# A change to a kernel

A Trainium2 kernel in raw Bass. Each change is traced through the code before it is run; then its result is given, and at the end why.

## The inputs

From the reference program:

~~~python
kernel_name = 'mk_prb_d2_jaxref_r4_c7d531'
~~~

The reference program's inputs, by name, type and shape:

~~~text
L0_attn_hidden_states: float32 [4, 1024, 256]
L0_attn_alpha: float32 [1, 1, 256]
L0_attn_fc_w: float32 [256, 256]
L0_attn_fc_b: float32 [256]
L0_attn_fc_r_w: float32 [256, 256]
L0_attn_fc_r_b: float32 [256]
L0_attn_fc_i_w: float32 [256, 256]
L0_attn_fc_i_b: float32 [256]
L0_attn_fc_gate_w: float32 [256, 256]
L0_attn_fc_gate_b: float32 [256]
L0_attn_norm_w: float32 [256]
L0_attn_norm2_w: float32 [256]
L0_attn_mlp_gate_w: float32 [768, 256]
L0_attn_mlp_gate_b: float32 [768]
L0_attn_mlp_fc_w: float32 [768, 256]
L0_attn_mlp_fc_b: float32 [768]
L0_attn_out_w: float32 [256, 768]
L0_attn_out_b: float32 [256]
L0_ffn_fast_b: float32 [16, 16]
L0_ffn_w_fc: float32 [1024, 256]
L0_ffn_w_proj: float32 [256, 1024]
L0_ffn_u: float32 [1024, 16]
L0_ffn_v: float32 [16, 256]
L0_ffn_gate: float32 []
L1_attn_norm_w: float32 [256]
L1_attn_skip_w: float32 [512, 256]
L1_attn_in_w: float32 [512, 256]
L1_attn_conv_w: float32 [512, 4]
L1_attn_conv_b: float32 [512]
L1_attn_wd1: float32 [64, 512]
L1_attn_wd2: float32 [512, 64]
L1_attn_wd2_b: float32 [512]
L1_attn_wB: float32 [16, 512]
L1_attn_wC: float32 [16, 512]
L1_attn_A_log: float32 [512, 16]
L1_attn_W_D: float32 [512]
L1_attn_out_w: float32 [256, 512]
L1_ffn_gate_w: float32 [256, 8]
L1_ffn_gate_b: float32 [8]
L1_ffn_w1: float32 [8, 256, 2048]
L1_ffn_b1: float32 [8, 2048]
L1_ffn_w2: float32 [8, 1024, 256]
L1_ffn_b2: float32 [8, 256]
~~~

## The kernel

This version passes the check below. Parts that the changes do not touch are left out, as marked.

~~~python
import math
from contextlib import ExitStack
import concourse.bass as bass
from concourse import mybir
P = 128
F32 = mybir.dt.float32
F32R = mybir.dt.float32r
BF16 = mybir.dt.bfloat16
I32 = mybir.dt.int32
U32 = mybir.dt.uint32
ALU = mybir.AluOpType
ACT = mybir.ActivationFunctionType
AX_X = mybir.AxisListType.X
NTOK = 4096
SEQ = 1024
D = 256
KD = D // P
T = 512
NCH = NTOK // T
CPS = SEQ // T
SUB = T // P
MLP = 768
KM = MLP // P
HID = 1024
KH = HID // P
# ... lines 26 to 29 left out
BANKS = 8
# ... lines 31 to 42 left out
NE = 8
TOPK = 2
FF = 1024
KF = FF // P
NJ = NTOK // P
NPICK = TOPK * NJ
# ... lines 49 to 53 left out
EXT = 4
REC = D + EXT
FMS = 4
def layer0(nc, dram):
    for name, shape in (("rec", (NSLOT, REC)), ("ext", (P, NJ, EXT))):
        dram[name] = nc.dram_tensor("scratch_" + name, shape, F32, kind="Internal").ap()
# ... lines 60 to 66 left out
    with ExitStack() as ctx:
        def sb(name, shape, dt=F32):
            return ctx.enter_context(nc.sbuf_tensor(name, shape, dt))
        def sem(name):
            return ctx.enter_context(nc.semaphore(name))
        bank = [ctx.enter_context(nc.psum_tensor(f"bank{i}", [P, T], F32)) for i in range(BANKS)]
# ... lines 73 to 78 left out
        brow = sb("brow", [P, D])
# ... lines 80 to 92 left out
        sp = sb("sp", [P, 3, KD])
# ... lines 94 to 100 left out
        xn1 = sb("xn1", [P, SUB, D])
# ... lines 102 to 135 left out
        drained = [sem(f"drained{i}") for i in range(BANKS)]
# ... lines 137 to 151 left out
        s_ln = sem("s_ln")
# ... lines 153 to 168 left out
        def wait_filled(eng, g, c):
            b, i = place[g]
            eng.wait_ge(filled[b], c * uses + (uses + i + 1))
        def wait_drained(eng, g, c):
            b, i = place[g]
            eng.wait_ge(drained[b], c * uses + (uses + i + 1))
# ... lines 175 to 291 left out
            def decay(c):
                for k in range(KD):
                    wait_drained(act, f"R{k}", c)
                    if k == 0:
                        act.wait_ge(s_scan, (c + 1) * KD + KD)
                    act.activation(aT[:, k], rT[:, k], ACT.Exp, scale=ca[:, k:k + 1]).then_inc(s_a, 1)
# ... lines 298 to 346 left out
            def step(ins, then_wait=True):
                ins.then_inc(s_prep, 1)
                n[0] += 1
                if then_wait:
                    dve.wait_ge(s_prep, n[0])
# ... lines 352 to 495 left out
        def _(pe):
# ... lines 497 to 503 left out
            for a in range(2):
                for k in range(KD):
                    last = mm(bank[1 + a][:], inv_d[:], wabs[:, k, a], start=(k == 0), stop=(k == KD - 1))
            last.then_inc(p_prep, 1)
            wabs = abs_j.rearrange("p k (a n) -> p (k a) n", a=2)
            for k in range(KH):
                last = mm(bank[3][:, 0:D], inv_h[:], wabs[:, k], start=(k == 0), stop=(k == KH - 1))
            last.then_inc(p_prep, 1)
            pe.wait_ge(s_prep, LOWZ_STEP)
            for k in range(KD):
                for a in range(2):
                    last = mm(bank[4 + 2 * k + a][:], low_z[:, k * P:(k + 1) * P], low_u[:, a * T:(a + 1) * T],
# ... lines 516 to 519 left out
            first = order.index("XT0")
# ... lines 521 to 525 left out
            def product(g, w, cols, rhs, nk, c, ready=None):
# ... lines 527 to 532 left out
                for k in range(nk):
                    if ready is not None:
                        ready(1, k)
                    last = mm(ps(g)[:], w[0][:, k, cols], rhs[1][:, k], start=False, stop=(k == nk - 1))
                inc_filled(last, g)
            def turn(g, src, k, c):
                wait_bank(pe, g, c)
                for s in range(SUB):
                    last = pe.transpose(ps(g)[:, s * P:(s + 1) * P], src[:, s, k * P:(k + 1) * P], ident[:])
# ... lines 542 to 563 left out
            with pe.Fori(0, NCH) as c:
# ... lines 565 to 571 left out
                for m in range(KH):
                    if m == FMS:
                        wait_bank(pe, "MS", c)
                        for k in range(KD):
                            pe.wait_ge(s_sq, c * KD + (k + 1))
                            last = mm(ps("MS")[:], inv_d[:], sq[:, k], start=(k == 0), stop=(k == KD - 1))
# ... lines 578 to 585 left out
                for j in range(2):
                    wait_bank(pe, f"O{j}", c)
                    for s in (2 * j, 2 * j + 1):
                        cols = slice(s * P, (s + 1) * P)
# ... lines 590 to 597 left out
                        for m in range(KM):
                            if s == 0:
                                wait_drained(pe, f"MF{m}", c)
                            last = mm(out, mT[:, m, cols], w_o[:, m], start=False, stop=(s % 2 == 1 and m == KM - 1),
# ... lines 602 to 610 left out
                for s in range(SUB):
                    for k in range(KD):
                        if s == 0:
                            wait_drained(pe, f"N{k}", c)
                        last = mm(ps("L")[:, s * 8:(s + 1) * 8], xn1T[:, k, s * P:(s + 1) * P], gw[:, k],
# ... lines 616 to 619 left out
E_IN = 512
KE = E_IN // P
NST = 16
DR = 64
TAPS = 4
PAD = TAPS - 1
# ... lines 626 to 628 left out
for _name, _n in (("norm_w", KD), ("conv_w", KE * TAPS), ("conv_b", KE), ("dt_b", KE), ("A_log", KE * NST),
                  ("W_D", KE)):
# ... lines 631 to 633 left out
def mamba(nc, dram):
    HALF = KE // 2
    NB = 5
    NA = 4
    NG = 4
    NU = 2 * NST
# ... lines 640 to 646 stand in the diff
        p = q - 1 if g[0] == "O" else q + 2 if g[:2] == "IN" else q + 1
# ... lines 648 to 653 stand in the diff
    with ExitStack() as ctx:
        def sb(name, shape, dt=F32):
            return ctx.enter_context(nc.sbuf_tensor("m_" + name, shape, dt))
        def sem(name):
            return ctx.enter_context(nc.semaphore("m_" + name))
        y = ctx.enter_context(nc.psum_tensor("m_y", [P, HALF, T], F32))
        da = [ctx.enter_context(nc.psum_tensor(f"m_da{i}", [P, T], F32)) for i in range(NA)]
        cb = ctx.enter_context(nc.psum_tensor("m_cb", [P, T], F32))
        rb = ctx.enter_context(nc.psum_tensor("m_rb", [P, T], F32))
        dram["held"] = ExitStack()
        first = dram["held"].enter_context(nc.sbuf_tensor("m_first", [P, KE * (PAD + 2 * T) + 2 * KD * E_IN], F32))
        w_first = dram["held"].enter_context(nc.semaphore("m_w_first"))
        dram["first"], dram["w_first"] = first, w_first
        xpad = first[:, 0:KE * (PAD + 2 * T)].rearrange("p (e t) -> p e t", e=KE)
        w_si = first[:, KE * (PAD + 2 * T):].rearrange("p (k n) -> p k n", k=KD)
# ... lines 669 to 671 left out
        w_dt = sb("w_dt", [DR, E_IN])
# ... lines 673 to 677 left out
        xr = sb("xr", [P, KD, T])
        xres = xr[:].rearrange("p k t -> p (k t)").rearrange("p (s d) -> p s d", d=D)
        spare = sb("spare", [P, 4, KE, T])
        cv, ez, w, lw = spare[:, 1], spare[:, 1], spare[:, 2], spare[:, 3]
        y1 = [[spare[:, 0, 0:HALF], spare[:, 0, HALF:KE]], [sb("y1", [P, HALF, T])[:]] * 2]
        bcr = spare[DR:DR + 2 * NST, 1, KE - 1]
        pk = spare[:, 2:4]
        xs = [sb(f"xs{h}", [P, KE, T]) for h in range(2)]
        sk = [sb(f"sk{h}", [P, KE, T]) for h in range(2)]
        dl = [sb(f"dl{h}", [P, KE, T]) for h in range(2)]
        ux = [sb(f"ux{h}", [P, KE, T]) for h in range(2)]
        drb = sb("drb", [DR + 2 * NST, T])
        dr = drb[0:DR]
        brow = drb[DR:DR + 2 * NST]
        bc3 = [sb(f"bc3{h}", [3 * 2 * NST, T], BF16) for h in range(2)]
        bc2 = spare[DR:DR + 2 * NST, 1, KE - 2].bitcast(BF16)[:, 0:T]
        diag = sb("diag", [P, KE, P])
        bb = sb("bb", [P, 2, NG, T])
        work = sb("work", [P, NB + 4, HALF, T])
        bx, hc = work[:, 0:NB], work[:, NB:NB + 4]
        rows = sb("rows", [P, 2, REC])
        hh = sb("hh", [P, 2, HALF, T])
        mo = sb("mo", [P, 2, D])
# ... lines 701 to 706 stand in the diff
            n = math.prod(shape[1:])
            at = used[0]
            used[0] += n
            assert used[0] <= plan.shape[1]
            flat = plan[0:shape[0], at:at + n]
            if dt is not F32:
# ... lines 713 to 715 left out
        lg, m8, i8 = part([P, NJ, NE]), part([P, NJ, 8]), part([P, NJ, 8], U32)
        pick, oh, wts, ex = part([P, TOPK, NJ]), part([P, NPICK, NE]), part([P, TOPK, NJ]), part([P, 3, NJ])
        upper, ones, io_e, io_m, io_t = part([P, P]), part([P, P]), part([P, NE]), part([P, TMAX]), part([1, NT])
        tot, incl, cmp = part([P, NE, NPICK]), part([P, NE, NPICK]), part([P, NE, TMAX])
        nt, tend, base, dstf = part([P, NE]), part([P, NE]), part([P, NE]), part([P, NPICK])
        before, cmpt, texf, tex = part([P, NPICK, NE]), part([1, NT, NE]), part([1, NT]), part([1, NT], I32)
        ext = part([P, NJ, EXT])
# ... lines 723 to 728 stand in the diff
        b_in = [sem(f"b_in{i}") for i in range(2)]
        rows_in, picks_out = [sem(f"rows_in{i}") for i in range(2)], [sem(f"picks_out{i}") for i in range(2)]
        s_id, s_sel, s_pad, s_prep, s_A = sem("s_id"), sem("s_sel"), sem("s_pad"), sem("s_prep"), sem("s_A")
        filled, drained = sem("filled"), sem("drained")
        s_xp, s_pk, s_sum, s_cv, s_silu = sem("s_xp"), sem("s_pk"), sem("s_sum"), sem("s_cv"), sem("s_silu")
        s_row, s_ez, s_ln, s_wm, s_c, s_lw, s_dl, s_ux = (sem("s_row"), sem("s_ez"), sem("s_ln"), sem("s_wm"), sem("s_c"),
# ... lines 735 to 737 left out
        s_y1, s_diag, s_hi, s_res, s_mid, s_low = (sem("s_y1"), sem("s_diag"), sem("s_hi"), sem("s_res"), sem("s_mid"),
                                                   sem("s_low"))
        block = ctx.enter_context(nc.Block())
        def wait_filled(eng, g, p):
            eng.wait_ge(filled, turn[g, p] + 1)
        def wait_drained(eng, g, p):
            eng.wait_ge(drained, turn[g, p] + 1)
        def conv_w(e, k):
            at = V1["conv_w"] + e * TAPS + k
            return vec[:, at:at + 1]
        def column(name, e):
            return vec[:, V1[name] + e:V1[name] + e + 1]
        def region(p, e):
            at = PAD + (p % 2) * T
            return xpad[:, e, at:at + T]
        w_loads = [(w_x[:, :, 0:DR], dram["w_x"][:, :, 2 * NST:2 * NST + DR]),
                   (w_x[:, :, DR:DR + 2 * NST], dram["w_x"][:, :, 0:2 * NST]), (w_dt[:], dram["w_dt"]),
                   (w_out[:], dram["w_out"])]
        @block.sync
        def _(sp):
            sp.dma_start(lg, dram["logits"]).then_inc(lg_in, 16)
            sp.dma_start(vec[:], dram["vec1"]).then_inc(vec_in, 16)
            sp.dma_start(w_si, dram["w_si"]).then_inc(w_si_in, 16)
# ... lines 761 to 771 stand in the diff
                wait_filled(sp, "SK3", p - 1)
                sp.dma_start(xr[:], dram["xrT"][p * P:(p + 1) * P]).then_inc(xr_in, 16)
            def load_res(p):
                if p + 2 < NCH:
                    wait_filled(sp, "SK3", p + 2)
                if p > 0:
                    wait_filled(sp, "O1", p - 1)
                sp.dma_start(xres, dram["x1p"][p * T:(p + 1) * T, :].rearrange("(s p) d -> p s d", p=P)).then_inc(res_in, 16)
            def store_b(p):
                sp.wait_ge(s_row, p + 1)
                sp.dma_start(bT[p], brow[0:NST]).then_inc(b_out, 16)
            def load_b(G):
                p, j = G // 8, G % 4
                if p >= NCH:
                    return
                if G % 8 == 0:
                    sp.wait_ge(b_out, 16 * (p + 1))
                if G >= 2:
                    sp.wait_ge(s_bx, (G - 1) * NG)
                src = bT[p:p + 1, j * NG:(j + 1) * NG, :].to_broadcast([P, NG, T])
                sp.dma_start(bb[:, G % 2], src).then_inc(b_in[G % 2], 16)
            def store_rows(p, j):
# ... lines 794 to 815 stand in the diff
                load_b(8 * q + 2)
                load_b(8 * q + 3)
                more_rows(32 * q + 0)
                if q > 0:
                    load_res(q - 1)
                load_b(8 * q + 4)
# ... lines 822 to 824 left out
                if q + 2 < NCH:
                    if q > 0:
                        wait_filled(sp, "O1", q - 1)
                    load_xr(q + 2)
# ... lines 829 to 848 left out
            at = T + NTOK - T
            sp.dma_start(dram["mo"][at:at + 2 * P, :].rearrange("(s p) d -> p s d", p=P), mo[:]).then_inc(mo_out, 16)
            wait_drained(sp, "O1", NCH - 1)
            at = T + NTOK - 2 * P
            sp.dma_start(dram["mo"][at:at + 2 * P, :].rearrange("(s p) d -> p s d", p=P), mo2).then_inc(mo_out, 16)
            sp.wait_ge(mo_out, 32 * NCH)
        @block.gpsimd
        def _(pool):
            identity(pool, ident, s_id)
            pool.memset(sel[:], 0.0).then_inc(s_sel, 1)
            for k in range(3):
                pool.wait_ge(s_sel, k + 1)
                pool.affine_select(out=sel[:], in_=sel[:], compare_op=ALU.not_equal, fill=1.0, base=-(2 * NST * k + NST),
                                   pattern=[[-1, NST]], channel_multiplier=1).then_inc(s_sel, 1)
            pool.memset(xpad[:, :, 0:PAD], 0.0).then_inc(s_pad, 1)
            pool.memset(ones, 1.0).then_inc(s_c0, 1)
            pool.wait_ge(s_c0, 1)
            pool.affine_select(out=upper, in_=ones, compare_op=ALU.is_gt, fill=0.0, base=0, pattern=[[1, P]],
                               channel_multiplier=-1).then_inc(s_c0, 1)
            pool.iota(io_e, pattern=[[1, NE]], base=0, channel_multiplier=0,
                      allow_small_or_imprecise_dtypes=True).then_inc(s_c0, 1)
# ... lines 870 to 875 stand in the diff
                taps = pk[:, e % 2]
                pool.wait_ge(s_pk, (p * KE + e + 1) * TAPS)
                pool.tensor_tensor(taps[:, 0:2], taps[:, 0:2], taps[:, 2:4], ALU.add).then_inc(s_sum, 1)
                pool.wait_ge(s_sum, p * KE + e + 1)
                pool.tensor_tensor(cv[:, e], taps[:, 0], taps[:, 1], ALU.add).then_inc(s_cv, 1)
            def alone(q, n):
# ... lines 882 to 888 stand in the diff
            def times_x(p, j):
                cols = slice(HALF * j, HALF * (j + 1))
                pool.wait_ge(s_dl, 2 * p + j + 1)
                pool.wait_ge(s_silu, 2 * p + 1)
                pool.tensor_tensor(ux[p % 2][:, cols], dl[p % 2][:, cols], xs[p % 2][:, cols], ALU.mult).then_inc(s_ux, 1)
            def extra(q, n):
                p = q + 1
                if n == 2 and q >= 1:
                    times_x(q, 1)
                if p >= NCH or p < 0:
                    return
                if n in (1, 4, 7, 10):
                    conv(p, n // 3)
                if n == 17:
                    pool.wait_ge(s_row, p + 1)
                    pool.wait_ge(s_hi, p + 1)
                    alone(q, n)
                    pool.tensor_tensor(bcr, brow, bc3[p % 2][DR:DR + 2 * NST], ALU.subtract).then_inc(s_res, 1)
                    pool.wait_ge(s_res, p + 1)
                if n == 21:
                    pool.wait_ge(s_mid, 2 * p + 2)
                    alone(q, n)
                    pool.tensor_tensor(bc3[p % 2][0:2 * NST], bcr, bc2, ALU.subtract).then_inc(s_low, 1)
                    pool.wait_ge(s_low, p + 1)
                if p == 0:
                    return
                if n in (24, 29):
                    j = (n - 24) // 5
                    cols = slice(HALF * j, HALF * (j + 1))
                    pool.wait_ge(s_wm, 4 * p + 2 * j + 2)
                    pool.tensor_tensor(w[:, cols], ez[:, cols], w[:, cols], ALU.subtract).then_inc(s_c, 1)
                if n in (26, 30):
                    j = (n - 26) // 4
                    cols = slice(HALF * j, HALF * (j + 1))
                    pool.wait_ge(s_c, 2 * p + j + 1)
                    pool.wait_ge(s_ln, p + 1)
                    pool.tensor_tensor(lw[:, cols], lw[:, cols], w[:, cols], ALU.add).then_inc(s_lw, 1)
                if n in (27, 31):
                    j = (n - 27) // 4
                    cols = slice(HALF * j, HALF * (j + 1))
                    pool.wait_ge(s_lw, 2 * p + j + 1)
                    pool.tensor_tensor(dl[p % 2][:, cols], lw[:, cols], dl[p % 2][:, cols], ALU.add).then_inc(s_dl, 1)
                if n == 28:
                    times_x(p, 0)
            def inputs(u):
                q, n = u // NU, u % NU
                if n % NST == 0:
                    pool.wait_ge(s_ux, 2 * q + n // NST + 1)
# ... lines 937 to 942 stand in the diff
                slot = bb[:, (u // NG) % 2, n % NG:n % NG + 1]
                pool.tensor_tensor(bx[:, u % NB], ux[q % 2][:, cols], slot.to_broadcast([P, HALF, T]), ALU.mult).then_inc(s_bx, 1)
            for n in range(NU):
                extra(-1, n)
# ... lines 947 to 969 stand in the diff
            act.activation(A[:], vec[:, V1["A_log"]:V1["A_log"] + KE * NST], ACT.Exp).then_inc(s_prep, 1)
            act.wait_ge(s_id, 2)
            for e in range(KE):
                act.activation(diag[:, e], ident[:], ACT.Copy, scale=column("W_D", e)).then_inc(s_diag, 1)
            def take_in(p, e):
                wait_filled(act, f"IN{e}", p)
                act.activation(region(p, e), rb[:], ACT.Copy).then_inc(drained, 1)
            def taps(p, e, half):
                wait_drained(act, f"IN{e}", p)
                if p >= 1:
                    act.wait_ge(s_dl, 2 * p)
                if p * KE + e >= 2:
                    act.wait_ge(s_cv, p * KE + e - 1)
                at = (p % 2) * T
                for k in (0, 1) if half == 0 else (2,):
                    act.activation(pk[:, e % 2, k], xpad[:, e, at + k:at + k + T], ACT.Copy, scale=conv_w(e, k)).then_inc(s_pk, 1)
                if half == 1:
                    act.activation(pk[:, e % 2, PAD], region(p, e), ACT.Identity, scale=conv_w(e, PAD),
                                   bias=column("conv_b", e)).then_inc(s_pk, 1)
            def take_skip(p, e):
                wait_filled(act, f"SK{e}", p)
                if p >= 2:
                    act.wait_ge(s_y1, 2 * (p - 1))
                act.activation(sk[p % 2][:, e], rb[:], ACT.Copy).then_inc(drained, 1)
            def silu(p):
                act.wait_ge(s_cv, (p + 1) * KE)
                wait_drained(act, "SK3", p)
                act.activation(xs[p % 2][:], cv, ACT.Silu).then_inc(s_silu, 1)
                act.activation(sk[p % 2][:], sk[p % 2][:], ACT.Silu).then_inc(s_silu, 1)
            def take_rows(p):
                wait_filled(act, "BD", p)
                if p >= 1:
                    act.wait_ge(b_out, 16 * p)
                    act.wait_ge(s_low, p)
                if p >= 2:
                    act.wait_ge(s_cb, (p - 1) * NU)
                act.activation(brow, rb[DR:DR + 2 * NST], ACT.Copy).then_inc(s_row, 1)
                act.activation(bc3[p % 2][DR:DR + 2 * NST, :], rb[DR:DR + 2 * NST], ACT.Copy).then_inc(s_hi, 1)
                act.activation(dr, rb[0:DR], ACT.Copy).then_inc(drained, 1)
            def take_rest(p):
                act.wait_ge(s_res, p + 1)
                act.activation(bc2, bcr, ACT.Copy).then_inc(s_mid, 1)
                act.wait_ge(s_mid, 2 * p + 1)
                act.activation(bc3[p % 2][2 * NST:4 * NST, :], bc2, ACT.Copy).then_inc(s_mid, 1)
            def take_step(p, e):
                wait_filled(act, f"DT{e}", p)
                if e == HALF:
                    act.wait_ge(s_low, p + 1)
                if p >= 2:
                    act.wait_ge(s_exp, (p - 1) * NU * HALF)
# ... lines 1020 to 1026 left out
            def extra(q, n):
                p, p2 = q + 1, q + 2
                if 0 <= p2 < NCH:
                    if n in (26, 28, 30):
                        take_in(p2, (n - 26) // 2)
                if 0 <= p < NCH:
                    if n == 0:
                        take_in(p, 3)
                    if n < 12 and n % 3 < 2:
                        taps(p, n // 3, n % 3)
                    if n in (2, 4, 6, 8):
                        take_skip(p, (n - 2) // 2)
                if q > 0 and n in (10, 12):
                    take_out(q - 1, (n - 10) // 2)
                if 0 <= p < NCH:
                    if n == 12:
                        silu(p)
                    if n == 16:
                        take_rows(p)
                    if n == 18:
                        take_rest(p)
                    if n in (18, 20, 22, 24):
                        take_step(p, (n - 18) // 2)
                    if n in (21, 25):
                        half = (n - 21) // 4
                        wait_drained(act, f"DT{2 * half + 1}", p)
                        both = ez[:, HALF * half:HALF * (half + 1)]
                        act.activation(both, both, ACT.Exp, scale=-1.0).then_inc(s_ez, 1)
                    if n == 25:
                        act.wait_ge(s_ez, 2 * p + 2)
                        act.activation(lw, ez, ACT.Ln, bias=1.0).then_inc(s_ln, 1)
                    if n in (22, 26):
                        half = (n - 22) // 4
                        both = slice(HALF * half, HALF * (half + 1))
                        act.wait_ge(s_ez, 2 * p + half + 1)
                        act.activation(w[:, both], ez[:, both], ACT.Identity, bias=1.0).then_inc(s_wm, 1)
                    if n in (23, 27):
                        half = (n - 23) // 4
                        both = slice(HALF * half, HALF * (half + 1))
                        act.wait_ge(s_wm, 4 * p + 2 * half + 1)
                        act.activation(w[:, both], w[:, both], ACT.Identity, bias=-1.0).then_inc(s_wm, 1)
            def decay(u, i):
                q, n = u // NU, u % NU
                if n % NST == 0 and i == 0:
                    act.wait_ge(s_dl, 2 * q + n // NST + 1)
                    act.wait_ge(s_A, 1)
                d = u * HALF + i
                if d >= NA:
                    act.wait_ge(s_scan, d - NA + 1)
                e = HALF * (n // NST) + i
                at = e * NST + n % NST
                act.activation(da[d % NA][:], dl[q % 2][:, e], ACT.Exp, scale=A[:, at:at + 1]).then_inc(s_exp, 1)
            def keep(u):
                q, n = u // NU, u % NU
                if q % 2 == 0:
                    act.wait_ge(s_scan, (u + 1) * HALF)
                    if q >= 2:
                        act.wait_ge(s_scan, (u - NU + 1) * HALF)
# ... lines 1085 to 1101 stand in the diff
                keep(u)
                if u + 2 < STEPS:
                    decay(u + 2, 1)
                extra(u // NU, u % NU)
            take_out(NCH - 1, 0)
            wait_filled(act, "O1", NCH - 1)
            act.activation(mo2, da[0][:].rearrange("p (s d) -> p s d", s=2), ACT.Copy).then_inc(drained, 1)
        @block.vector
        def _(dve):
            done = [0]
            def step(ins, wait=True):
                ins.then_inc(s_d, 1)
                done[0] += 1
                if wait:
                    dve.wait_ge(s_d, done[0])
# ... lines 1117 to 1128 left out
            dve.wait_ge(s_d, NJ)
            for j in range(NJ):
                step(dve.max_index(i8[:, j], m8[:, j], lg[:, j]), False)
            step(dve.tensor_tensor(ex[:, 0], m8[:, :, 1], m8[:, :, 0], ALU.subtract))
            step(dve.tensor_copy(pick, i8[:, :, 0:TOPK].rearrange("p j k -> p k j")))
            dve.wait_ge(s_c0, 6)
            picks = pick.rearrange("p k (j o) -> p (k j) o", o=1).to_broadcast([P, NPICK, NE])
            step(dve.tensor_tensor(oh, picks, over(io_e, NPICK), ALU.is_equal))
            dve.wait_ge(s_ex, 1)
            step(dve.tensor_scalar(ex[:, 2], ex[:, 1], 1.0, None, ALU.add))
            step(dve.reciprocal(wts[:, 0], ex[:, 2]))
            step(dve.tensor_tensor(wts[:, 1], ex[:, 1], wts[:, 0], ALU.mult))
            step(dve.tensor_copy(ext[:, :, 1], wts[:, 1]), False)
# ... lines 1142 to 1147 stand in the diff
                step(dve.tensor_tensor_scan(incl[:, e], onesrow, tot[:, e], 0.0, ALU.mult, ALU.add), False)
            dve.wait_ge(s_d, done[0])
            step(dve.tensor_tensor(cmp, over(io_m, NE), incl[:, :, NPICK - 1:NPICK].to_broadcast([P, NE, TMAX]), ALU.is_lt))
            step(dve.tensor_reduce(nt, cmp, AX_X, ALU.add))
            step(dve.tensor_tensor_scan(tend, ones[:, 0:NE], nt, 0.0, ALU.mult, ALU.add))
            step(dve.tensor_tensor(base, tend, nt, ALU.subtract))
            step(dve.tensor_scalar(base, base, float(S), None, ALU.mult))
            step(dve.tensor_tensor(incl, incl, tot, ALU.subtract))
            step(dve.tensor_tensor(before, ps_before.rearrange("p (a e) -> p a e", e=NE),
                                   incl.rearrange("p e a -> p a e"), ALU.add))
            step(dve.tensor_tensor(before, before, over(base, NPICK), ALU.add))
            step(dve.tensor_tensor(before, before, oh, ALU.mult))
            step(dve.tensor_reduce(dstf, before, AX_X, ALU.add))
            step(dve.tensor_copy(dst[:], dstf))
            step(dve.tensor_tensor(cmpt, io_t.rearrange("p (t o) -> p t o", o=1).to_broadcast([1, NT, NE]),
                                   over(tend[0:1, :], NT), ALU.is_ge))
# ... lines 1164 to 1176 stand in the diff
                dve.wait_ge(s_dl, j + 1)
                dve.wait_ge(s_silu, 1)
                dve.tensor_tensor(ux[0][:, cols], dl[0][:, cols], xs[0][:, cols], ALU.mult).then_inc(s_ux, 1)
            def finish(p, j):
                u = p * NU + (j + 1) * NST
                dve.wait_ge(s_y, u)
                if p >= 2 - j:
                    wait_filled(dve, "O1", p - 2 + j)
                dve.wait_ge(s_silu, 2 * p + 2)
                dve.tensor_tensor(y1[j][p % 2], y[:], sk[p % 2][:, HALF * j:HALF * (j + 1)], ALU.mult).then_inc(s_y1, 1)
            for u in range(STEPS):
                q, n = u // NU, u % NU
# ... lines 1189 to 1192 left out
                if u >= 2 and ((u - 2) // NU) % 2 == 0:
                    dve.wait_ge(s_carry, (u - 2) // NU // 2 * NU + (u - 2) % NU + 1)
                for i in range(HALF):
# ... lines 1196 to 1198 left out
                    dve.tensor_tensor_scan(hh[:, u % 2, i], da[d % NA][:], bx[:, u % NB, i],
                                           0.0 if q % 2 == 0 else carry[:, n % NST, e:e + 1], ALU.mult, ALU.add).then_inc(s_scan, 1)
                dve.wait_ge(s_cb, u + 1)
                dve.wait_ge(s_scan, (u + 1) * HALF)
# ... lines 1203 to 1206 left out
                dve.tensor_tensor(hc[:, u % 4], hh[:, u % 2],
                                  cb[:].rearrange("p (o t) -> p o t", o=1).to_broadcast([P, HALF, T]), ALU.mult).then_inc(s_hc, 1)
# ... lines 1209 to 1214 left out
        def _(pe):
            mm = pe.matmul
            pe.wait_ge(w_si_in, 16)
            pe.wait_ge(s_prep, 1 + KD)
            pe.wait_ge(s_id, 2)
            pe.wait_ge(s_sel, 4)
# ... lines 1221 to 1245 stand in the diff
                    pe.wait_ge(res_in, 16 * (p + 1))
                    for s in (2 * j, 2 * j + 1):
                        at = slice((s % 2) * D, (s % 2 + 1) * D)
                        mm(to[:, at], ident[:], xres[:, s], start=(s % 2 == 0), stop=False, skip_group_check=True)
                        for e in range(KE):
                            last = mm(to[:, at], y1[e // HALF][p % 2][:, e % HALF, s * P:(s + 1) * P], w_out[:, e],
                                      start=False, stop=(e == KE - 1 and s % 2 == 1), skip_group_check=True)
                last.then_inc(filled, 1)
            def pieces(q, n):
                if n in ahead:
                    p = chunk_of(ahead[n], q)
                    if p is not None:
                        piece(ahead[n], p)
            def spread(u):
                q, n = u // NU, u % NU
                if n == 0:
                    pe.wait_ge(s_low, q + 1)
                    pe.wait_ge(s_hi, q + 1)
                    pe.wait_ge(s_mid, 2 * q + 2)
                if u >= 1:
                    pe.wait_ge(s_hc, u)
                at = n % NST
# ... lines 1268 to 1278 left out
            for u in range(STEPS):
# ... lines 1280 to 1291 left out
                for i in range(HALF):
                    last = mm(y[:, i], ident[:], hc[:, u % 4, i], start=False, stop=(n % NST == NST - 1))
# ... lines 1294 to 1299 left out
D_STEPS = 2 * NJ + 3 + 6 + 1 + NE + 15
PAIRS = KF // 2
SPLITS = 2 * PAIRS
def experts(nc, dram):
    with ExitStack() as ctx:
        def sb(name, shape, dt=F32):
            return ctx.enter_context(nc.sbuf_tensor("e_" + name, shape, dt))
        def sem(name):
            return ctx.enter_context(nc.semaphore("e_" + name))
        NS = S // P
        HR = 4
        TURN_AT, ROWS_AT = 2, 4
        turned = [ctx.enter_context(nc.psum_tensor(f"e_turned{i}", [P, KD, S], F32)) for i in range(2)]
        hbank = [ctx.enter_context(nc.psum_tensor(f"e_h{i}", [P, 2, S], F32)) for i in range(HR)]
        obank = [ctx.enter_context(nc.psum_tensor(f"e_o{i}", [P, NS, D], F32)) for i in range(2)]
        ident = sb("ident", [P, P])
        tex = sb("tex", [1, NT], I32)
        first, w_first = dram["first"], dram["w_first"]
# ... lines 1318 to 1333 left out
        texb_in, s_texf, s_place, s_share, s_w, s_yw = (sem("texb_in"), sem("texf"), sem("place"), sem("share"), sem("w"),
# ... lines 1335 to 1341 left out
        s_turn, s_xT, s_h, s_sg, s_ac, s_o, s_y = (sem("turn"), sem("xT"), sem("h"), sem("sg"), sem("ac"), sem("o"),
                                                   sem("y"))
# ... lines 1344 to 1392 left out
        def _(sp):
# ... lines 1394 to 1399 left out
            def load_rows(t, i):
                sp.wait_ge(s_turn, t + 1)
                sp.wait_ge(s_w, t + 1)
                sp.dma_start(xg[i][:], dram["rec"][bass.ds(t * S, S), :].rearrange("(s p) d -> p s d", p=P)).then_inc(x_in[i], 16)
# ... lines 1404 to 1445 left out
        def _(act):
# ... lines 1447 to 1461 left out
            def tile(t, g, i, follows):
                act.wait_ge(b1_in[i], g * 16 + 16)
                for m in range(KF):
                    act.wait_ge(s_h, t * KF + (H0 + m + 1))
                    act.wait_ge(s_ac, t * KF + (AC0 + m - 1))
                    act.activation(sg[:, m % 2], hbank[m % HR][:, 1], ACT.Silu,
                                   bias=b1[i][:, KF + m:KF + m + 1]).then_inc(s_sg, 1)
# ... lines 1469 to 1481 left out
        def _(dve):
# ... lines 1483 to 1493 left out
            def low(t, i, mm):
# ... lines 1495 to 1497 left out
                both = slice(2 * mm, 2 * mm + 2)
# ... lines 1499 to 1538 left out
        def _(pe):
            mm = pe.matmul
            pe.wait_ge(s_id, 2)
            def turn(t, g, i):
# ... lines 1543 to 1545 left out
                for k in range(KD):
                    for s in range(NS):
                        last = pe.transpose(turned[i][:, k, s * P:(s + 1) * P], xg[i][:, s, k * P:(k + 1) * P], ident[:])
                last.then_inc(s_turn, 1)
            def first(t, i, m):
# ... lines 1551 to 1631 left out
    dram = {n: nc.dram_tensor("in_" + n, v.shape, F32, kind="ExternalInput").ap() for n, v in arrays.items()}
# ... lines 1633 to 1637 left out
    dram = dict(dram)
# ... lines 1639 to 1642 left out
        dram[name] = nc.dram_tensor("scratch_" + name, shape, dt, kind="Internal").ap()
# ... lines 1644 to 1648 left out
~~~

## The check

Each version is built for the chip and then run in the instruction-level simulator with its race detector on. The run must end, and the outputs must be finite and agree with the reference within bounds. A version can fail by a data race, a semaphore race, a deadlock, NaN or inf, wrong values, a read of memory that it has not written, or a refusal by the build. The simulator fills memory that was never written with NaN and refuses most reads of bytes that still belong to an earlier tile.

## Change 1, to the kernel above

~~~diff
--- before.py
+++ after.py
@@ -640,7 +640,8 @@
     STEPS = NCH * NU
     C0 = DR + NST
     AHEAD = 3
-    PRE = 14
+    PRE = 8
+    JPRE = PRE // TOPK
     ahead = {2 * k: g for k, g in enumerate(("SK0", "SK1", "SK2", "SK3", "O0", "O1", None, "BD", "DT0", "DT1", "DT2", "DT3",
                                              "IN0", "IN1", "IN2", "IN3")) if g}
     def chunk_of(g, q):
@@ -648,6 +649,7 @@
         return p if 0 <= p < NCH else None
     slots = [(-2, n) for n in range(24, NU)] + [(q, n) for q in range(-1, NCH) for n in range(NU)]
     order = [(ahead[n], chunk_of(ahead[n], q)) for q, n in slots if n in ahead and chunk_of(ahead[n], q) is not None]
+    store_at = [u for u in range(STEPS) if u % 9 in (2, 6)]
     order += [("O0", NCH - 1), ("O1", NCH - 1)]
     turn = {key: k for k, key in enumerate(order)}
     bT = nc.dram_tensor("scratch_bT", (NCH, NST, T), F32, kind="Internal").ap()
@@ -701,6 +703,7 @@
         mo2 = hh[:, 0, 0].rearrange("p (s d) -> p s d", d=D)
         dst = sb("dst", [P, NPICK], I32)
         carry = sb("carry", [P, NST, KE])
+        rows_pre = work[:, NB - 2:NB].rearrange("p a b t -> p (a b t)")[:, 0:JPRE * REC].rearrange("p (j d) -> p j d", d=REC)
         plan = hc.rearrange("p a b t -> p (a b t)")
         used = [0]
         def part(shape, dt=F32):
@@ -723,6 +726,8 @@
         onesrow = ones[:, 0:NPICK]
         ps_before, ps_total = y[:, 0], y[:, 1]
         res_in = sem("res_in")
+        pre_in, s_place, pre_out = sem("pre_in"), sem("s_place"), sem("pre_out")
+        s_part, s_dr, s_ln0, s_relu = sem("s_part"), sem("s_dr"), sem("s_ln0"), sem("s_relu")
         vec_in, w_si_in = sem("vec_in"), sem("w_si_in")
         lg_in, s_c0, s_d, s_ex, s_mm, s_out = sem("lg_in"), sem("c0"), sem("d"), sem("ex"), sem("mm"), sem("plan_out")
         w_in, xr_in, mo_out, b_out = sem("w_in"), sem("xr_in"), sem("mo_out"), sem("b_out")
@@ -761,11 +766,11 @@
             sp.dma_start(xr[:], dram["xrT"][0:P]).then_inc(xr_in, 16)
             for tile, src in w_loads:
                 sp.dma_start(tile, src).then_inc(w_in, 16)
+            sp.dma_start(rows_pre[:, :, 0:D],
+                         dram["xn1"][0:JPRE * P, :].rearrange("(j p) d -> p j d", p=P)).then_inc(pre_in, 16)
             def load_rows(j):
-                if j >= NJ:
-                    return
-                if j >= 2:
-                    sp.wait_ge(picks_out[j % 2], 16 * TOPK * (j // 2))
+                if j >= JPRE + 2:
+                    sp.wait_ge(picks_out[j % 2], 16 * TOPK * ((j - JPRE) // 2))
                 sp.dma_start(rows[:, j % 2, 0:D], dram["xn1"][j * P:(j + 1) * P, :]).then_inc(rows_in[j % 2], 16)
                 sp.dma_start(rows[:, j % 2, D:REC], dram["ext"][:, j, :]).then_inc(rows_in[j % 2], 16)
             def load_xr(p):
@@ -794,22 +799,20 @@
                 wait_drained(sp, f"O{j}", p)
                 at = T + p * T + 2 * j * P
                 sp.dma_start(dram["mo"][at:at + 2 * P, :].rearrange("(s p) d -> p s d", p=P), mo[:]).then_inc(mo_out, 16)
-            sp.wait_ge(s_d, D_STEPS)
+            load_xr(1)
+            store_b(0)
+            load_b(0)
+            load_b(1)
+            sp.wait_ge(s_d, D_STEPS + 1)
             sp.dma_start(dram["ext"], ext).then_inc(s_out, 16)
             sp.dma_start(dram["tex"], tex).then_inc(s_out, 16)
             sp.wait_ge(s_out, 32)
             sp.dma_start(tex0[:], dram["tex"][0:1, 0:1]).then_inc(tex0_in, 16)
-            load_rows(0)
-            load_rows(1)
-            load_xr(1)
-            store_b(0)
-            load_b(0)
-            load_b(1)
-            for j in range(2, PRE // TOPK + 1):
-                load_rows(j)
+            load_rows(JPRE)
+            load_rows(JPRE + 1)
             def more_rows(at):
-                for j in range(PRE // TOPK + 1, NJ):
-                    first = 5 * (TOPK * j - PRE) + 2
+                for j in range(JPRE + 2, NJ):
+                    first = store_at[TOPK * j - PRE]
                     if at + 8 <= first < at + 16:
                         load_rows(j)
             for q in range(NCH):
@@ -870,6 +873,7 @@
             pool.iota(io_m, pattern=[[S, TMAX]], base=0, channel_multiplier=0,
                       allow_small_or_imprecise_dtypes=True).then_inc(s_c0, 1)
             pool.iota(ext[:, :, 0].bitcast(I32), pattern=[[P, NJ]], base=T, channel_multiplier=1).then_inc(s_c0, 1)
+            pool.iota(rows_pre[:, :, D].bitcast(I32), pattern=[[P, JPRE]], base=T, channel_multiplier=1).then_inc(s_place, 1)
             pool.iota(io_t, pattern=[[1, NT]], base=0, channel_multiplier=0,
                       allow_small_or_imprecise_dtypes=True).then_inc(s_c0, 1)
             def conv(p, e):
@@ -882,7 +886,8 @@
                 pool.wait_ge(s_cv, (q + 2) * KE)
                 if q >= 0:
                     pool.wait_ge(s_bx, min(q * NU + n + AHEAD + 1, STEPS))
-                    stores = [a // TOPK % 2 for a in range(PRE + (q * NU + n + 3) // 5)]
+                    pool.wait_ge(pre_out, 16 * PRE)
+                    stores = [a // TOPK % 2 for a in range(PRE, PRE + sum(v <= q * NU + n for v in store_at)) if a < NPICK]
                     for i in range(2):
                         if i in stores:
                             pool.wait_ge(picks_out[i], 16 * stores.count(i))
@@ -937,6 +942,8 @@
                 if n % NG == 0:
                     G = u // NG
                     pool.wait_ge(b_in[G % 2], 16 * (G // 2 + 1))
+                if u == NB - 2:
+                    pool.wait_ge(pre_out, 16 * PRE)
                 if u >= NB:
                     pool.wait_ge(s_scan, (u - NB + 1) * HALF)
                 cols = slice(HALF * (n // NST), HALF * (n // NST + 1))
@@ -947,23 +954,26 @@
             def spread_rows(a):
                 j, k = a // TOPK, a % TOPK
                 if k == 0:
-                    pool.wait_ge(rows_in[j % 2], 32 * (j // 2 + 1))
+                    pool.wait_ge(rows_in[j % 2], 32 * ((j - JPRE) // 2 + 1))
                 at = k * NJ + j
                 pool.indirect_dma_start(dram["rec"][:, :], bass.IndirectOffsetOnAxis(ap=dst[:, at:at + 1], axis=0),
                                         rows[:, j % 2, :], None).then_inc(picks_out[j % 2], 16)
-            pool.wait_ge(s_d, D_STEPS)
+            pool.wait_ge(s_d, D_STEPS + 1)
+            pool.wait_ge(pre_in, 16)
             for a in range(PRE):
-                spread_rows(a)
+                j, at = a // TOPK, a % TOPK * NJ + a // TOPK
+                pool.indirect_dma_start(dram["rec"][:, :], bass.IndirectOffsetOnAxis(ap=dst[:, at:at + 1], axis=0),
+                                        rows_pre[:, j, :], None).then_inc(pre_out, 16)
             for u in range(AHEAD):
                 inputs(u)
             for u in range(STEPS):
                 if u + AHEAD < STEPS:
                     inputs(u + AHEAD)
-                if u % 5 == 2 and PRE + u // 5 < NPICK:
-                    spread_rows(PRE + u // 5)
+                if u in store_at and PRE + store_at.index(u) < NPICK:
+                    spread_rows(PRE + store_at.index(u))
                 extra(u // NU, u % NU)
             for i in range(2):
-                pool.wait_ge(picks_out[i], 16 * NPICK // 2)
+                pool.wait_ge(picks_out[i], 16 * (NPICK - PRE) // 2)
         @block.scalar
         def _(act):
             act.wait_ge(vec_in, 16)
@@ -1085,17 +1095,57 @@
                     j = n // NST
                     act.activation(carry[:, n % NST, HALF * j:HALF * (j + 1)], hh[:, u % 2, :, T - 1], ACT.Copy).then_inc(s_carry, 1)
             act.wait_ge(s_pad, 1)
-            for q, n in slots[:8 + NU]:
-                if (q, n) == (-1, 27):
-                    extra(q, n)
-                    for u in range(2):
-                        decay(u, 0)
-                        decay(u, 1)
-                    continue
-                extra(q, n)
-                if (q, n) == (-2, 28):
+            def silu_part(e, signal):
+                act.wait_ge(s_cv, e + 1)
+                act.activation(xs[0][:, e], cv[:, e], ACT.Silu).then_inc(signal, 1)
+            def distance(e):
+                wait_filled(act, f"DT{e}", 0)
+                if e == HALF:
+                    act.wait_ge(s_low, 1)
+                act.activation(ez[:, e], da[e][:], ACT.Abs, bias=column("dt_b", e)).then_inc(drained, 2 if e == 0 else 1)
+            def smaller(j):
+                wait_drained(act, f"DT{HALF * j + 1}", 0)
+                both = ez[:, HALF * j:HALF * (j + 1)]
+                act.activation(both, both, ACT.Exp, scale=-1.0).then_inc(s_ez, 1)
+            for e in range(KE):
+                take_in(0, e)
+                taps(0, e, 0)
+                taps(0, e, 1)
+                if e == 0:
                     act.wait_ge(s_d, 2 * NJ + 1)
                     act.activation(ex[:, 1], ex[:, 0], ACT.Exp).then_inc(s_ex, 1)
+                if e == 2:
+                    take_skip(0, 0)
+            for e in range(1, KE):
+                take_skip(0, e)
+                silu_part(e - 1, s_part)
+            silu_part(KE - 1, s_silu)
+            act.activation(sk[0][:], sk[0][:], ACT.Silu).then_inc(s_silu, 1)
+            wait_filled(act, "BD", 0)
+            act.activation(dr, rb[0:DR], ACT.Copy).then_inc(s_dr, 1)
+            act.activation(brow, rb[DR:DR + 2 * NST], ACT.Copy).then_inc(s_row, 1)
+            act.activation(bc3[0][DR:DR + 2 * NST, :], rb[DR:DR + 2 * NST], ACT.Copy).then_inc(s_hi, 1)
+            act.wait_ge(s_res, 1)
+            act.activation(bc2, bcr, ACT.Copy).then_inc(s_mid, 1)
+            act.wait_ge(s_mid, 1)
+            act.wait_ge(s_hi, 1)
+            act.activation(bc3[0][2 * NST:4 * NST, :], bc2, ACT.Copy).then_inc(s_mid, 1)
+            distance(0)
+            distance(1)
+            smaller(0)
+            distance(2)
+            distance(3)
+            smaller(1)
+            for j, signal in ((0, s_ln0), (1, s_ln)):
+                both = slice(HALF * j, HALF * (j + 1))
+                act.wait_ge(s_ez, j + 1)
+                act.activation(lw[:, both], ez[:, both], ACT.Ln, bias=1.0).then_inc(signal, 1)
+            take_in(1, 0)
+            for u in range(2):
+                decay(u, 0)
+                decay(u, 1)
+            take_in(1, 1)
+            take_in(1, 2)
             for u in range(STEPS):
                 if u + 2 < STEPS:
                     decay(u + 2, 0)
@@ -1142,6 +1192,8 @@
             step(dve.tensor_tensor(ext[:, :, 2], wts[:, 0], wts[:, 1], ALU.subtract), False)
             step(dve.tensor_copy(ext[:, :, 3], pick[:, 0]), False)
             dve.wait_ge(s_d, done[0])
+            dve.wait_ge(s_place, 1)
+            step(dve.tensor_copy(rows_pre[:, :, D + 1:REC], ext[:, 0:JPRE, 1:EXT]), False)
             dve.wait_ge(s_mm, 2)
             step(dve.tensor_copy(tot, ps_total.rearrange("p (a e) -> p e a", e=NE)))
             for e in range(NE):
@@ -1164,13 +1216,26 @@
             step(dve.tensor_reduce(texf, cmpt, AX_X, ALU.add))
             step(dve.tensor_scalar(texf, texf, float(NE - 1), None, ALU.min))
             step(dve.tensor_copy(tex, texf))
-            assert done[0] == D_STEPS, done[0]
+            assert done[0] == D_STEPS + 1, done[0]
             for j in range(2):
                 cols = slice(HALF * j, HALF * (j + 1))
+                for e in (HALF * j, HALF * j + 1):
+                    wait_filled(dve, f"DT{e}", 0)
+                    dve.tensor_scalar(dl[0][:, e], da[e][:], column("dt_b", e), 0.0, ALU.add, ALU.max).then_inc(s_relu, 1)
+                dve.wait_ge(s_ez, j + 1)
+                dve.tensor_scalar(w[:, cols], ez[:, cols], 1.0, None, ALU.add).then_inc(s_wm, 1)
+                dve.wait_ge(s_wm, 2 * j + 1)
+                dve.tensor_scalar(w[:, cols], w[:, cols], -1.0, None, ALU.add).then_inc(s_wm, 1)
                 dve.wait_ge(s_wm, 2 * j + 2)
                 dve.tensor_tensor(w[:, cols], ez[:, cols], w[:, cols], ALU.subtract).then_inc(s_c, 1)
+            dve.wait_ge(s_relu, KE)
+            for j in range(2):
+                cols = slice(HALF * j, HALF * (j + 1))
                 dve.wait_ge(s_c, j + 1)
-                dve.wait_ge(s_ln, 1)
+                if j == 0:
+                    dve.wait_ge(s_ln0, 1)
+                else:
+                    dve.wait_ge(s_ln, 1)
                 dve.tensor_tensor(lw[:, cols], lw[:, cols], w[:, cols], ALU.add).then_inc(s_lw, 1)
                 dve.wait_ge(s_lw, j + 1)
                 dve.tensor_tensor(dl[0][:, cols], lw[:, cols], dl[0][:, cols], ALU.add).then_inc(s_dl, 1)
@@ -1221,25 +1286,34 @@
             pe.wait_ge(s_diag, KE)
             def piece(g, p):
                 to = da[0] if (g, p) == ("O1", NCH - 1) else rb
-                if turn[g, p] > 0 and to is rb:
+                if turn[g, p] > 0 and not (p == 0 and g[:2] in ("IN", "DT")) and to is rb:
                     pe.wait_ge(drained, turn[g, p])
                 if g[:2] in ("IN", "SK"):
                     e = int(g[2:])
                     if g == "IN0":
                         pe.wait_ge(xr_in, p * 16 + 16)
                     col = (E_IN if g[:2] == "IN" else 0) + e * P
+                    to = da[e] if (g[:2], p) == ("IN", 0) else rb
                     for k in range(KD):
-                        last = mm(rb[:], w_si[:, k, col:col + P], xr[:, k], start=(k == 0), stop=(k == KD - 1))
+                        last = mm(to[:], w_si[:, k, col:col + P], xr[:, k], start=(k == 0), stop=(k == KD - 1))
                 elif g == "BD":
                     if p == 0:
                         pe.wait_ge(w_in, 16 * len(w_loads))
-                    pe.wait_ge(s_silu, 2 * p + 1)
+                    if p > 0:
+                        pe.wait_ge(s_silu, 2 * p + 1)
                     for e in range(KE):
+                        if p == 0 and e < KE - 1:
+                            pe.wait_ge(s_part, e + 1)
+                        elif p == 0:
+                            pe.wait_ge(s_silu, 1)
                         last = mm(rb[0:DR + 2 * NST, :], w_x[:, e], xs[p % 2][:, e], start=(e == 0), stop=(e == KE - 1))
                 elif g[:2] == "DT":
                     e = int(g[2:])
-                    wait_drained(pe, "BD", p)
-                    last = mm(rb[:], w_dt[:, e * P:(e + 1) * P], dr, start=True, stop=True)
+                    if p == 0:
+                        pe.wait_ge(s_dr, 1)
+                    else:
+                        wait_drained(pe, "BD", p)
+                    last = mm((da[e] if p == 0 else rb)[:], w_dt[:, e * P:(e + 1) * P], dr, start=True, stop=True)
                 else:
                     j = int(g[1:])
                     pe.wait_ge(s_y1, 2 * p + 2)
~~~

### Trace

Step 1. Diff inventory, in order.
- Constants: PRE 14 to 8, JPRE = 4, `store_at` lists u with u % 9 in (2, 6).
- `rows_pre` is a view of work slots NB-2 and NB-1. New semaphores: pre_in, s_place, pre_out, s_part, s_dr, s_ln0, s_relu.
- SP: preload of rows_pre, new load_rows counts, load_xr/store_b/load_b moved before the plan stores, D_STEPS + 1, new more_rows placement.
- Pool: iota into rows_pre; `alone` waits on pre_out and recounts picks_out; `inputs` waits on pre_out at u == 3; spread_rows counts; PRE scatters from rows_pre.
- ACT: the prologue over slots becomes a hand-written order of take_in, taps, take_skip, silu, BD and DT drains.
- DVE: copy into rows_pre; relu and w steps for chunk 0; s_ln0.
- PE: chunk 0's IN and DT products go to da[e] without a drained wait; BD waits on s_part; DT waits on s_dr.

Step 2. rows_pre size. JPRE*REC = 4 * 260 = 1040 floats; work[:, 3:5] holds 2*2*512 = 2048. It fits. The plan lies in hc, slots 5 to 8 of work, so the two are disjoint.

Step 3. Who fills rows_pre? Columns 0:256 come by DMA (pre_in), column 256 by iota (s_place), columns 257:260 by the DVE copy, step D_STEPS + 1. The scatter follows `pool.wait_ge(s_d, D_STEPS + 1)` and `pool.wait_ge(pre_in, 16)`, and DVE itself waits `s_place` before its copy. All 260 columns are covered. Reuse as bx[3] is at u = 3, behind `pool.wait_ge(pre_out, 16 * PRE)`; u = 4 follows in the same queue. That access is closed.

Step 4. Row counts. j = 4 and 5 are loaded first. j = 6 waits picks_out[0] >= 32*((6-4)//2) = 32, which is both scatters of j = 4. spread_rows for j = 6 waits rows_in[0] >= 32*2 = 64. Last, j = 31: picks_out[1] >= 32*13, thirteen earlier odd rows 5 to 29, correct. The final wait is 16*56/2 = 448 = 28 scatters per parity, correct. store_at has 28*2 + 1 = 57 entries in 256 steps (u = 254 included), and 56 are needed.

Step 5. Turn numbers, needed for ACT and PE. Slots start at (-2, 24). IN uses p = q + 2, so (-2, 24), (-2, 26), (-2, 28), (-2, 30) give IN0 to IN3 of chunk 0: turns 0 to 3. At q = -1, SK0 to SK3 take turns 4 to 7, the O groups fall out of range, BD is 8, DT0 to DT3 are 9 to 12, and IN0 of chunk 1 is 13.

Step 6. What must PE see for each chunk 0 piece? The condition is `if turn[g, p] > 0 and not (p == 0 and g[:2] in ("IN", "DT")) and to is rb:` with `pe.wait_ge(drained, turn[g, p])`. IN0 to IN3 skip it and bring filled to 4. For SK0, `to` is rb, g[:2] is "SK", turn is 4: PE waits drained >= 4.

Step 7. What does ACT do meanwhile? The loop is `for e in range(KE): take_in(0, e)`, taps twice, and `if e == 2: take_skip(0, 0)`.
- e = 0: filled >= 1 is met, drained becomes 1; taps run; then the wait for s_d >= 65 and the Exp of ex.
- e = 1: filled >= 2, drained = 2; taps.
- e = 2: filled >= 3, drained = 3; taps wait s_cv >= 1, which Pool's first conv gives. Then take_skip(0, 0) runs `wait_filled(act, "SK0", 0)`: filled >= 5.

Step 8. Can filled reach 5 at that point? The fifth increment is SK0's own `last.then_inc(filled, 1)`, and SK0 sits behind PE's wait for drained >= 4. The fourth drained increment would be take_in(0, 3), which ACT issues only at e = 3, after take_skip(0, 0). Drained is 3, and ACT's later increments in the prologue (the remaining take_in, take_skip and distance) all lie behind the same stalled wait, as does its main loop. Printed DVE, Pool and SP code does not raise `drained`.

Step 9. Could another piece raise filled to 5 out of turn? The wait values are built on `order`, and a piece issued ahead of SK0 would be one of SK1 to SK3, BD, DT or a later one. SK1 to SK3 wait drained >= 5, 6 and 7; BD needs s_part, which ACT gives after this point; DT needs s_dr, likewise; IN of chunk 1 waits drained >= 13. PE's driving loop for the prologue is left out, but no such piece can complete while ACT is stuck. The circle therefore closes: ACT waits for filled 5, PE waits for drained 4.
In the old version take_in(0, 3) at (-1, 0) came before take_skip(0, 0) at (-1, 2), so drained was 4 there.

Step 10. Does the e = 0 wait stall earlier? ACT waits s_d >= 2*NJ+1 = 65: the max and max_index steps plus the subtraction, all from logits. DVE's next need of ACT is `s_ex`, after that. No cycle there.

Step 11. Remaining accesses. For DT of chunk 0, ACT's Abs and DVE's `tensor_scalar` both read da[e] after the same filled value with nothing between them. The Trainium skill's PSUM page counts two engines reading one bank and quadrant at once as a collision, so this is a possible conflict. It lies after SK0, BD and DT have been filled, which never happens. The drained sum for BD plus DT0 is 2, matching turns 8 and 9: distance(0) lifts 8 to 10, so the later counts agree. s_ln0 and s_ln guard their halves of lw, and s_relu >= 4 guards dl before its addition.

Step 12. Weighing. The circle between `take_skip(0, 0)` at e == 2 and PE's `pe.wait_ge(drained, turn[g, p])` for SK0 holds on every schedule and occurs in the prologue. The da[e] double read is only possible and comes later, so it is never reached. The forecast is a hang, with ACT and PE waiting on each other.

Verdict before the run: it deadlocks (chance of passing: 3 in 100).

### Result

The version read memory that it had not written, or went out of bounds.

~~~text
RuntimeError: Attempt to read data for psum tensor m_rb (id: 15) accessed memory that's potentially conflicting with
  - bank7 (line 72, 
~~~

## Trying a fix

The message, cut after "line 72,", names a read of `m_rb` (id 15) in bytes that still belong to `bank7` of `layer0`, allocated at line 72. The changed `piece` writes chunk 0's IN products to `da[e]`, but `take_in` still copies `rb[:]`. `take_in(0, 0)` comes before SK0, the first writer of `rb`. `take_in` must read `da[e]` for p == 0; redirecting PE would undo the change.

The circle of steps 6 to 8 lies behind it: `take_skip(0, 0)` must follow `take_in(0, 3)`. Skipping SK0's wait instead would let its drain satisfy IN3's count.

Two further waits are missing: the old `silu` had `wait_drained(act, "SK3", p)` before rereading `sk`, and step 11's double read of `da[e]` needs DVE to wait for ACT's drain.

~~~diff
--- before.py
+++ after.py
@@ -984,5 +984,6 @@
             def take_in(p, e):
                 wait_filled(act, f"IN{e}", p)
-                act.activation(region(p, e), rb[:], ACT.Copy).then_inc(drained, 1)
+                source = da[e] if p == 0 else rb
+                act.activation(region(p, e), source[:], ACT.Copy).then_inc(drained, 1)
             def taps(p, e, half):
                 wait_drained(act, f"IN{e}", p)
@@ -1115,5 +1116,5 @@
                     act.wait_ge(s_d, 2 * NJ + 1)
                     act.activation(ex[:, 1], ex[:, 0], ACT.Exp).then_inc(s_ex, 1)
-                if e == 2:
+                if e == KE - 1:
                     take_skip(0, 0)
             for e in range(1, KE):
@@ -1121,4 +1122,5 @@
                 silu_part(e - 1, s_part)
             silu_part(KE - 1, s_silu)
+            wait_drained(act, "SK3", 0)
             act.activation(sk[0][:], sk[0][:], ACT.Silu).then_inc(s_silu, 1)
             wait_filled(act, "BD", 0)
@@ -1221,5 +1223,5 @@
                 cols = slice(HALF * j, HALF * (j + 1))
                 for e in (HALF * j, HALF * j + 1):
-                    wait_filled(dve, f"DT{e}", 0)
+                    wait_drained(dve, f"DT{e}", 0)
                     dve.tensor_scalar(dl[0][:, e], da[e][:], column("dt_b", e), 0.0, ALU.add, ALU.max).then_inc(s_relu, 1)
                 dve.wait_ge(s_ez, j + 1)
~~~

Each `take_in(0, e)` now reads the bank that PE filled, and drained reaches 4 before ACT waits for SK0. The SK3 wait needs 8, which four inputs and four skips supply. DVE waits for 10 to 13, which `distance` supplies without needing DVE. The remaining risk is a second hidden fault in left-out lines, such as PE's prologue loop or a shifted `s_d` count. The printed counts agree, so a pass is more likely than not. Chance of passing: 77 in 100.

The patched version passed the check.

The run confirms that the refused read is gone and that the prologue finishes; the patched version was not run on a chip. The `source` line cures the fault and keeps the `da` banks. The other three hunks were not tested alone, so none of them is proven. Three orders differ from the change: SK0's copy now follows IN3's taps, the Silu over `sk[0]` waits for SK3's drain, and the DVE reads of `da[e]` wait for ACT's.

## Why change 1 failed

The rule comes from the stated check: the simulator refuses most reads of bytes that still belong to an earlier tensor. Before the change the IN products and their copy both used `rb`, so the wait in `take_in` covered the bank that it read.

`source = da[e] if p == 0 else rb` makes wait and operand agree again. By the code a chip would be harmed too: `xpad` would receive layer 0's leftovers, and the convolution would start from them. No chip run shows it.

The trace in hindsight. Step 7 is where it went wrong: "e = 0: filled >= 1 is met, drained becomes 1; taps run". It counted the semaphores of `take_in` and never compared its operand with the new target. Both lines are printed, and step 1 had itself noted that IN products move to `da[e]`.

The circle of steps 6 to 9 does stand by the printed counts, but it would come at e = 2, after the bad read at e = 0, so step 12 ranked the wrong fault first. That hang was not run. The patched version lacks it: `take_skip(0, 0)` moves to `e == KE - 1`, and SK0 keeps its wait.

Step 11's double read of `da[e]` is also a real hazard by the Trainium skill's PSUM page, and it was not shown by a run. The patched version orders it with `wait_drained(dve, f"DT{e}", 0)`.

Step 11's list also missed the wait dropped before the Silu over `sk[0]`. The patched version restores it; the failing run stopped before that line.

Step 3 misnumbers the DVE copy into `rows_pre`. It is traced before `step(dve.tensor_copy(tot, ...))`, as step 74 of the 98 that `D_STEPS + 1` counts. The wait for the whole count still covers it, so that step's conclusion holds.

To carry over. When a change redirects a producer to another buffer, find every consumer of that product and compare its operand with the new target before counting semaphores, including helpers the diff leaves untouched.
